# A change to a kernel

A Trainium2 kernel in raw Bass. Each change is traced through the code before it is run; then its result is given, and at the end why.

## The inputs

The reference program's inputs, by name, type and shape:

~~~text
x: float32 [6250, 64]
src: int32 [200000]
dst: int32 [200000]
edge_attr_8: float32 [200000, 8]
edge_attr_9: float32 [200000, 9]
L0_gnn_W_in: float32 [64, 64]
L0_gnn_b_in: float32 [64]
L0_gnn_W_l: float32 [3, 64, 128]
L0_gnn_b_l: float32 [3, 64]
L0_gnn_gamma_l: float32 [3, 64]
L0_gnn_beta_l: float32 [3, 64]
L1_gnn_W1: float32 [81, 128]
L1_gnn_b1: float32 [128]
L1_gnn_W2: float32 [128, 128]
L1_gnn_b2: float32 [128]
L1_gnn_W3: float32 [128, 64]
L1_gnn_b3: float32 [64]
L1_gnn_U1: float32 [128, 128]
L1_gnn_ub1: float32 [128]
L1_gnn_ln1_g: float32 [128]
L1_gnn_ln1_b: float32 [128]
L1_gnn_U2: float32 [128, 64]
L1_gnn_ub2: float32 [64]
L1_gnn_ln2_g: float32 [64]
L1_gnn_ln2_b: float32 [64]
L1_gnn_G: float32 [128, 64]
L1_gnn_gb: float32 [64]
~~~

## The kernel

This version passes the check below. Parts that the changes do not touch are left out, as marked.

~~~python
from contextlib import ExitStack
import concourse.bass as bass
from concourse import mybir
F32 = mybir.dt.float32
BF16 = mybir.dt.bfloat16
FP16 = mybir.dt.float16
I32 = mybir.dt.int32
U32 = mybir.dt.uint32
ALU = mybir.AluOpType
ACT = mybir.ActivationFunctionType
AX = mybir.AxisListType
P = 128
N_NODES, D, HID = 6250, 64, 128
N_EDGES, N_ATTR, LAYERS = 200000, 17, 3
J = -(-N_NODES // P)
NPAD = P * J
GT = 7
NG = J // GT
TB = 4
BE = TB * P
SLOTS = 4
BODY = SLOTS * BE
NB = -(-N_EDGES // BODY)
EPAD = NB * BODY
ET = EPAD // P
WD = 8
NW = NPAD // WD
WB = P // WD
WT = 3
WE = WT * P
GE = 32
EROWS = EPAD // GE - P // GE + 1
WG = 7
WQ = NW // WG
WCOLS = WD * J
WSLOTS = 4
QUAD = WSLOTS * WT
QUADS = WB // WSLOTS
RING = 4
BODIES = J // RING
PARTS = 3
MAX_WINDOW = WE - GE + 1
MAX_RANGE = 40.0
NORM_MAX = 8.0
LN_EPS = 1e-5
SUM_EPS = 1e-30
BIG = 1e30
DMA = 16
W_COLS, _at = {}, 0
for _name, _rows, _cols in [("w_l", 2 * D, LAYERS * D), ("w_in", D, D), ("W1x", D, HID), ("W1e", N_ATTR, HID),
                            ("W2", HID, HID), ("W3", HID, D), ("U1", 2 * D, HID), ("U2", HID, D), ("G", 2 * D, D),
                            ("b2", HID, 1), ("ln1_g", HID, 1), ("ln1_b", HID, 1)]:
    W_COLS[_name] = (_at, _rows, _cols)
    _at += _cols
W_TOTAL = _at
# ... lines 56 to 61 left out
V_TOTAL = _at
def build(nc, x_in, dst_in, prev_in, first_in, src_in, srcl_in, attr_in, w_in, v_in, out):
    with ExitStack() as ctx:
        def sb(name, shape, dt=F32):
            return ctx.enter_context(nc.sbuf_tensor(name, shape, dt))
        def sem(name):
            return ctx.enter_context(nc.semaphore(name))
        h_tab = nc.dram_tensor("h_tab", (NPAD, D), F32).ap()
        p_tab = nc.dram_tensor("p_tab", (NPAD, HID), F32).ap()
        scan_rows = nc.dram_tensor("scan_rows", (EPAD, P), F32).ap()
        drop_d = nc.dram_tensor("drop_d", (1, EPAD + BODY), F32).ap()
        keep_d = nc.dram_tensor("keep_d", (1, EPAD + BODY), F32).ap()
        edge_d = nc.dram_tensor("edge_d", (EPAD // GE, GE), I32).ap()
        edge_w = nc.dram_tensor("edge_w", (EROWS, P), I32).ap()
        count_d = nc.dram_tensor("count_d", (J, P, J * P), FP16).ap()
# ... lines 77 to 80 left out
        ones = sb("ones", [P, P])
# ... lines 82 to 92 left out
        stage = sb("stage", [P, 2, GT, P])
# ... lines 94 to 101 left out
        iota_w, iota_s = sb("iota_w", [P, WCOLS], FP16), sb("iota_s", [P, P, QUAD], BF16)
# ... lines 103 to 109 left out
        def carve(at, n, parts=P):
            return arena[0:parts, at:at + n]
# ... lines 112 to 122 left out
        NE = WG * WE
        win_edges = carve(16416, NE, WQ).bitcast(I32)
        iota_i = carve(16416 + NE, WCOLS).bitcast(I32)
        win_rows, win_end_rows = (carve(at, WG * P, WQ).bitcast(I32).rearrange("p (c e) -> p c e", c=WG)
                                  for at in (16416, 16416 + NE + WCOLS))
        win_upto = carve(0, WG * P, WQ).rearrange("p (c e) -> p c e", c=WG)
        key_a, key_b = carve(0, NE, WQ), carve(NE, NE, WQ)
        BLK = J * P
        blocks = carve(0, RING * BLK // 2).bitcast(FP16).rearrange("p (r a d) -> p r a d", r=RING, a=J)
        at = RING * BLK // 2
        keyT_a = carve(at, WT * NW).rearrange("p (i w) -> p i w", i=WT)
        keyT_b = carve(at + WT * NW, WT * NW // 2).bitcast(BF16).rearrange("p (w i) -> p w i", i=WT)
        hot_a = carve(at + 2 * WT * NW, WSLOTS * WT * WCOLS // 2).bitcast(BF16)\
            .rearrange("p (s i c) -> p s i c", s=WSLOTS, i=WT)
        hot_b = carve(at + 2 * WT * NW + WSLOTS * WT * WCOLS // 2, QUAD * P // 2).bitcast(BF16)\
            .rearrange("p (c n) -> p c n", n=QUAD), \
            carve(at + WT * NW + WT * NW // 2, QUAD * P // 2).bitcast(BF16).rearrange("p (c n) -> p c n", n=QUAD)
        first_parts = carve(2 * BLK // 2, J * PARTS * D // 2).bitcast(BF16).rearrange("p (a c) -> p a c", a=J)
        parts = carve(at, J * PARTS * D // 2).bitcast(BF16).rearrange("p (a c) -> p a c", a=J)
        ps = ctx.enter_context(nc.psum_tensor("ps", [P, 8, 512], F32))
        xT = [ps[:, k, :] for k in range(SLOTS)]
        back = [ps[:, SLOTS + k, :] for k in range(SLOTS)]
        def W(name):
            a, r, c = W_COLS[name]
            return weights[0:r, a:a + c]
        def V(name, a=0, n=None):
            s, c = V_COLS[name]
            return rowvec[:, s + a:s + a + (c if n is None else n)]
        dst_tiles = dst_in.rearrange("o (t e) -> (o t) e", e=P)
        loaded = sem("loaded")
        consts = sem("consts")
        ids_ready = sem("ids_ready")
        setup = sem("setup")
        masks_ready, masks_stored = sem("masks_ready"), sem("masks_stored")
        tile_known, tile_fetched = sem("tile_known"), sem("tile_fetched")
        end_known, start_summed, ends_known = (sem(n) for n in ("end_known", "start_summed", "ends_known"))
        pack_ready, pack_stored = sem("pack_ready"), sem("pack_stored")
        rows_stored = sem("rows_stored")
        edges_loaded = sem("edges_loaded")
        win_tile_known, win_fetched = sem("win_tile_known"), sem("win_fetched")
        win_end_known, win_end_fetched = sem("win_end_known"), sem("win_end_fetched")
        gate_scaled = sem("gate_scaled")
        nodes_ready, nodes_searched, degrees_ready = sem("nodes_ready"), sem("nodes_searched"), sem("degrees_ready")
        node_tiles = sem("node_tiles")
        gran_known, gran_fetched = sem("gran_known"), sem("gran_fetched")
        ext_ready, ext_turned, diag_ready, ext_spread, way_known = (sem(n) for n in (
            "ext_ready", "ext_turned", "diag_ready", "ext_spread", "way_known"))
        keys_ready, keys_turned, keys_copied = sem("keys_ready"), sem("keys_turned"), sem("keys_copied")
        hot_ready, win_counted, block_part, block_free, bank_free = (sem(n) for n in (
            "hot_ready", "win_counted", "block_part", "block_free", "bank_free"))
        src_hot_ready = sem("src_hot_ready")
        block_stored = [sem(f"block_stored{r}") for r in range(2)]
        block_loaded = [sem(f"block_loaded{r}") for r in range(RING)]
        exp_in, exp_done, parts_ready, block_used, sums_read = (sem(n) for n in (
            "exp_in", "exp_done", "parts_ready", "block_used", "sums_read"))
        floored, ln_done = sem("floored"), sem("ln_done")
        h_ready, h_stored, p_ready, p_stored = (sem(n) for n in ("h_ready", "h_stored", "p_ready", "p_stored"))
        x_ready, y_ready, y_stored = sem("x_ready"), sem("y_ready"), sem("y_stored")
        attr_loaded = [sem(f"attr_loaded{k}") for k in range(SLOTS)]
        class PassSems:
            def __init__(self, tag):
                self.idx_ready = sem(tag + "idx_ready")
                self.xt_done = sem(tag + "xt_done")
                self.scan_done = sem(tag + "scan_done")
                self.scan_carried = sem(tag + "scan_carried")
                self.back_done = sem(tag + "back_done")
                self.out_ready = sem(tag + "out_ready")
                self.out_free = sem(tag + "out_free")
                self.ends_fetched = sem(tag + "ends_fetched")
                self.gathered = [sem(f"{tag}gathered{k}") for k in range(SLOTS)]
                self.mask_loaded = [sem(f"{tag}mask_loaded{k}") for k in range(SLOTS)]
                self.stored = [sem(f"{tag}stored{k}") for k in range(SLOTS)]
        class LayerPassSems(PassSems):
            def __init__(self, tag):
                super().__init__(tag)
                self.top_done = sem(tag + "top_done")
                self.diff_done = sem(tag + "diff_done")
                self.fall_done = sem(tag + "fall_done")
                self.shift_done = sem(tag + "shift_done")
                self.decay_done = sem(tag + "decay_done")
                self.term_done = sem(tag + "term_done")
                self.top_carried = sem(tag + "top_carried")
        class MessagePassSems(PassSems):
            def __init__(self, tag):
                super().__init__(tag)
                self.silu1_done = sem(tag + "silu1_done")
                self.w2_done = sem(tag + "w2_done")
                self.silu2_done = sem(tag + "silu2_done")
        node_staged, node_turned, node_copied, node_product, node_used = (sem(n) for n in (
            "node_staged", "node_turned", "node_copied", "node_product", "node_used"))
        G_IN, G_LAYER = 0, NG
        G_TABLE, G_SUM, G_UPDATE, G_OUT = (NG * (1 + LAYERS + n) for n in range(4))
# ... lines 215 to 217 left out
        NORM_IN, NORM_L, NORM_P, NORM_U, NORM_O = 1, 2, 2 + LAYERS, 3 + LAYERS, 4 + LAYERS
# ... lines 219 to 221 left out
        LOADS = 5
        @block.sync
        def _(sp):
# ... lines 225 to 236 left out
            sp.wait_ge(pack_stored, DMA)
            sp.dma_start(edge_w, bass.AP(edge_d.tensor, 0, [[GE, EROWS], [1, P]])).then_inc(rows_stored, DMA)
            sp.wait_ge(masks_ready, 2)
            for m, t in ((drop_d, drop_l), (keep_d, keep_l)):
# ... lines 241 to 244 left out
            def store_h():
                sp.dma_start(h_tab.rearrange("(j p) d -> p j d", p=P), hbuf[:, :, :])\
                  .then_inc(h_stored, DMA)
            def store_rows(e, c, i):
                for k in range(SLOTS):
                    sp.wait_ge(e.out_ready, SLOTS * c + k + 1 + SLOTS)
                    sp.dma_start(scan_rows[bass.ds(i * BODY + k * BE, BE), :].rearrange("(t p) f -> p t f", p=P),
                                 outrow[:, k, :, :]).then_inc(e.stored[k], DMA)
                for k in range(SLOTS):
                    sp.wait_ge(e.stored[k], DMA * (c + 1))
                sp.sem_inc(e.out_free, 1)
            def by_edges():
                for k in range(SLOTS):
                    sp.dma_start(segmask[0:D, k, :], drop_d[:, k * BE:(k + 1) * BE].partition_broadcast(D))\
                      .then_inc(e0.mask_loaded[k], DMA)
                sp.wait_ge(h_ready, 1)
                store_h()
                with sp.Fori(0, LAYERS) as l:
                    with sp.Fori(0, NB) as i:
                        c = l * NB + i
                        for k in range(SLOTS):
                            sp.wait_ge(e0.fall_done, SLOTS * c + k + 1)
                            sp.dma_start(segmask[0:D, k, :],
                                         drop_d[:, bass.ds((i + 1) * BODY + k * BE, BE)].partition_broadcast(D))\
                              .then_inc(e0.mask_loaded[k], DMA)
                        store_rows(e0, c, i)
                    sp.wait_ge(h_ready, l + 2)
                    store_h()
                for k in range(SLOTS):
                    sp.wait_ge(e0.mask_loaded[k], DMA * (LAYERS * NB + 1))
            def by_counts():
                def store_block(j, r, n):
                    sp.wait_ge(block_part, (WB // 2) * (j + 1))
                    sp.dma_start(count_d[bass.ds(j, 1), :, :].rearrange("o p c -> (o p) c"),
                                 blocks[:, r, :, :].rearrange("p a d -> p (a d)")).then_inc(block_stored[r], DMA)
                    sp.wait_ge(block_stored[r], DMA * n)
                    sp.sem_inc(block_free, 1)
# ... lines 282 to 285 left out
                def load_block(l, j, r):
                    sp.wait_ge(block_used, l * J + j + 1)
                    sp.dma_start(blocks[:, r, :, :].rearrange("p a d -> p (a d)"),
                                 count_d[bass.ds(j, 1), :, :].rearrange("o p c -> (o p) c"))\
                      .then_inc(block_loaded[r], DMA)
# ... lines 291 to 330 left out
        def _(pool):
            for t in (ident, neg_ident, shift, wrap):
                pool.memset(t[:, :], 0.0).then_inc(consts, 1)
            pool.memset(ones[:, :], 1.0).then_inc(consts, 1)
            pool.iota(end_idx[:, :], [[P, J]], base=0, channel_multiplier=1).then_inc(ids_ready, 1)
            pool.iota(win_no[:, :], [[WQ, WG]], base=0, channel_multiplier=1).then_inc(ids_ready, 1)
            pool.iota(step_i[:, :], [[P // GE, WT]], base=0, channel_multiplier=0).then_inc(ids_ready, 1)
            pool.iota(iota_i[:, :], [[1, WCOLS]], base=0, channel_multiplier=0).then_inc(ids_ready, 1)
            pool.wait_ge(consts, 5)
            for t, fill, base, pattern in ((ident, 1.0, 0, [[-1, P]]), (neg_ident, -1.0, 0, [[-1, D]]),
# ... lines 341 to 362 left out
            for j in range(J):
                pool.indirect_dma_start(wide[:, j, :].bitcast(I32), None, dst_tiles,
                                        bass.IndirectOffsetOnAxis(ap=end_idx[:, j:j + 1].bitcast(U32), axis=0))\
                    .then_inc(tile_fetched, DMA)
            pool.wait_ge(gran_fetched, WG * WT * DMA)
            pool.wait_ge(tile_fetched, J * DMA)
            def gather(e, c, i, table, width):
                for k in range(SLOTS):
                    pool.wait_ge(e.xt_done, SLOTS * c + k + 1)
                    pool.tensor_copy(idx[:, k, :], src_all[:, bass.ds(i * (SLOTS * TB) + k * TB, TB)])\
                        .then_inc(e.idx_ready, 1)
                    pool.wait_ge(e.idx_ready, SLOTS * c + k + 1)
                    pool.sem_inc(alone["pool"], 1)
                    for t in range(TB):
                        pool.indirect_dma_start(rows[:, k, t, 0:width], None, table,
                                                bass.IndirectOffsetOnAxis(ap=idx[:, k, t:t + 1].bitcast(U32), axis=0))\
                            .then_inc(e.gathered[k], DMA)
            def fetch_ends(e):
                for j in range(J):
                    pool.indirect_dma_start(ends[:, j, :], None, scan_rows,
                                            bass.IndirectOffsetOnAxis(ap=end_idx[:, j:j + 1].bitcast(U32), axis=0))\
                        .then_inc(e.ends_fetched, DMA)
# ... lines 385 to 411 left out
            gain, bias = (V(n).unsqueeze(1).to_broadcast([P, J, D]) for n in ("ln2_g", "ln2_b"))
            pool.tensor_tensor(hbuf[:, :, :], ybuf[:, :, :], bias, ALU.mult).then_inc(gate_scaled, 1)
            pool.wait_ge(gate_scaled, 1)
            pool.tensor_tensor(ybuf[:, :, :], ybuf[:, :, :], gain, ALU.mult).then_inc(gate_scaled, 1)
            pool.tensor_tensor(hbuf[:, :, :], hbuf[:, :, :], xres[:, :, :], ALU.add).then_inc(gate_scaled, 1)
        @block.tensor
        def _(pe):
            def turn(n, s, width):
                pe.wait_ge(node_staged, n + 1)
                pe.wait_ge(node_copied, n + 1)
                pe.sem_inc(alone["pe"], 1)
                for t in range(GT):
                    last = pe.transpose(ps[0:width, 2 * s + t // TB, (t % TB) * P:(t % TB + 1) * P],
                                        stage[:, s, t, 0:width], ident[:, :])
                last.then_inc(node_turned, 1)
            def multiply(n, s, width, products, slots):
                pe.wait_ge(node_copied, n + 3)
                pe.wait_ge(node_used, n + 3 - slots)
                bank = 4 + 2 * s if slots == 2 else 4
                for w, cols in products:
                    per = 512 // cols
                    for t in range(GT):
                        last = pe.matmul(ps[:, bank + t // per, (t % per) * cols:(t % per + 1) * cols],
                                         stageT[0:width, s, t * P:(t + 1) * P], w, start=True, stop=True)
                    bank += 2
                last.then_inc(node_product, 1)
            def node_phase(n0, width, products, slots=2):
                turn(n0, 0, width)
                with pe.Fori(0, NG // 2) as i:
                    for s in range(2):
                        turn(n0 + 2 * i + s + 1, 1 - s, width)
                        multiply(n0 + 2 * i + s, s, width, products, slots)
                multiply(n0 + NG - 1, 0, width, products, slots)
# ... lines 445 to 451 left out
            def node_starts():
                pe.wait_ge(end_known, 1)
                pe.matmul(ps[:, 2, 0:J], shift[:, :], end_f[:, :], start=True, stop=False, skip_group_check=True)
                pe.matmul(ps[:, 2, 1:J], wrap[:, :], end_f[:, 0:J - 1], start=False, stop=True, skip_group_check=True)\
                  .then_inc(start_summed, 1)
            node_phase(G_IN, D, [(W("w_in"), D)])
            pe.wait_ge(ext_ready, 1)
            pe.transpose(ps[:, 0, 0:P], extreme[:, :], ident[:, :]).then_inc(ext_turned, 1)
            pe.wait_ge(diag_ready, 2)
            pe.matmul(ps[:, 1, 0:P], ones[:, :], diag[:, :], start=True, stop=True).then_inc(ext_spread, 1)
            pe.matmul(ps[:, 2, 0:1], ones[:, :], peak[:, 3:4], start=True, stop=True).then_inc(ext_spread, 1)
            def layer_product(l):
                node_phase(l * NG + G_LAYER, 2 * D, [(weights[:, bass.ds(l * D + W_COLS["w_l"][0], D)], D)])
            def by_edges():
                node_starts()
                pe.wait_ge(degrees_ready, 3)
                with pe.Fori(0, LAYERS) as l:
                    with pe.Fori(0, NB) as i:
                        c = l * NB + i
                        b = c * SLOTS
                        for k in range(SLOTS):
                            pe.wait_ge(e0.gathered[k], TB * DMA * (c + 1))
                            pe.wait_ge(e0.term_done, b + k + 1)
                            for t in range(TB):
                                last = pe.matmul(xT[k][0:D, t * P:(t + 1) * P], rows[:, k, t, 0:D], ident[:, :],
                                                 start=(t == 0), stop=(t == TB - 1), skip_group_check=True)
                            last.then_inc(e0.xt_done, 1)
                        for k in range(SLOTS):
                            pe.wait_ge(e0.top_done, b + k + 1)
                            pe.sem_inc(alone["pe"], 1)
                            pe.matmul(xT[k][0:D, :], neg_ident[:, :], top[:, k * BE + 1:(k + 1) * BE + 1],
                                      start=False, stop=True, skip_group_check=True).then_inc(e0.shift_done, 1)
                        for k in range(SLOTS):
                            pe.wait_ge(e0.scan_done, b + k + 1 + SLOTS)
                            pe.wait_ge(e0.out_ready, b + k + 1)
                            pe.sem_inc(alone["pe"], 1)
                            for t in range(TB):
                                o = k * BE + t * P + 1
                                pe.transpose(back[k][:, t * P:t * P + D], top[:, o:o + P], ident[0:D, 0:D])
                                last = pe.transpose(back[k][:, t * P + D:(t + 1) * P], scan[0:D, o:o + P], ident[0:D, 0:D])
                            last.then_inc(e0.back_done, 1)
                    layer_product(l)
            def by_counts():
                pe.wait_ge(keys_ready, 2)
                for n, (key, i) in enumerate((key, i) for key in (key_a, key_b) for i in range(WT)):
                    if n >= 2:
                        pe.wait_ge(keys_copied, 2 * (n - 1))
                    for g in range(WG):
                        last = pe.transpose(ps[:, 2 * (n % 2) + g // 4, (g % 4) * WQ:(g % 4 + 1) * WQ],
                                            key[:, g * WE + i * P:g * WE + (i + 1) * P], ident[0:WQ, 0:WQ])
                    last.then_inc(keys_turned, 1)
                def block_sums(j, r, rhs, a0=0, a1=J):
                    for a in range(a0, a1):
                        last = pe.matmul(ps[:, r % 2, 0:PARTS * D], blocks[:, r, a, :], rhs[:, a, :],
                                         start=(a == 0), stop=(a == J - 1), skip_group_check=True)
                    if a1 == J:
                        last.then_inc(block_used, 1)
                def count_windows(j, q):
                    pe.wait_ge(src_hot_ready, QUADS * j + q + 1)
                    for s in range(WSLOTS):
                        w = WB * j + WSLOTS * q + s
                        if s % 2 == 0:
                            pe.wait_ge(bank_free, (WB // 2) * j + (WSLOTS // 2) * q + s // 2 + 1)
                        pe.wait_ge(hot_ready, WT * (w + 1))
                        for i in range(WT):
                            last = pe.matmul(ps[:, 4 + s, 0:WCOLS], hot_b[q % 2][:, :, s * WT + i], hot_a[:, s, i, :],
                                             start=(i == 0), stop=(i == WT - 1))
                        last.then_inc(win_counted, 1)
                def first_sums_ready(j):
                    pe.wait_ge(block_part, (WB // 2) * (j + 1))
                    pe.wait_ge(sums_read, j + 1)
                def later_sums(l, j, r, n):
                    pe.wait_ge(sums_read, l * J + j + 1)
                    pe.wait_ge(block_loaded[r], DMA * n)
                    block_sums(j, r, parts)
                pe.sem_inc(block_used, RING)
                pe.sem_inc(win_counted, WSLOTS)
                for q in range(QUADS):
                    count_windows(0, q)
                pe.wait_ge(parts_ready, PARTS)
                with pe.Fori(0, J // 2) as i:
                    for r in range(2):
                        j = 2 * i + r
                        for q in range(QUADS):
                            count_windows(j + 1, q)
                            if q == 0:
                                first_sums_ready(j)
                            if q < QUADS - 1:
                                block_sums(j, r, first_parts, q * J // (QUADS - 1), (q + 1) * J // (QUADS - 1))
                first_sums_ready(J - 1)
                block_sums(J - 1, 0, first_parts)
# ... lines 543 to 560 left out
            with pe.Fori(0, NB) as i:
                b = i * SLOTS
                for k in range(SLOTS):
# ... lines 564 to 567 left out
                    for t in range(TB):
                        last = pe.matmul(xT[k][:, t * P:(t + 1) * P], rows[:, k, t, :], ident[:, :],
                                         start=False, stop=(t == TB - 1), skip_group_check=True)
                    last.then_inc(e1.xt_done, 1)
                for k in range(SLOTS):
                    pe.wait_ge(e1.silu1_done, b + k + 1)
                    pe.matmul(xT[k], W("W2"), bufA[:, k, :], start=True, stop=True).then_inc(e1.w2_done, 1)
                for k in range(SLOTS):
                    pe.wait_ge(e1.scan_done, b + k + 1 + SLOTS)
                    pe.wait_ge(e1.out_ready, b + k + 1)
                    for t in range(TB):
                        o = k * BE + t * P + 1
                        last = pe.transpose(back[k][:, t * P:(t + 1) * P], scan[:, o:o + P], ident[:, :])
                    last.then_inc(e1.back_done, 1)
            node_phase(G_SUM, HID, [(W("W3"), D)])
            node_phase(G_UPDATE, 2 * D, [(W("U1"), HID), (W("G"), D)], slots=1)
            node_phase(G_OUT, HID, [(W("U2"), D)])
        @block.scalar
        def _(act):
            def copy_turned(n, s, width, **func):
                act.wait_ge(node_turned, n + 1)
                act.wait_ge(node_product, n + 1)
                act.activation(stageT[0:width, s, :], ps[0:width, 2 * s:2 * s + 2, :].rearrange("p b c -> p (b c)")[:, 0:GT * P],
                               **(func or {"func": ACT.Copy})).then_inc(node_copied, 1)
            def node_phase(n0, width, **func):
                with act.Fori(0, NG // 2) as i:
                    for s in range(2):
                        copy_turned(n0 + 2 * i + s, s, width, **func)
                copy_turned(n0 + NG - 1, 0, width, **func)
            def sqrt(n):
                act.wait_ge(var_ready, n)
                act.activation(rstd[:, :], var[:, :], ACT.Sqrt).then_inc(sd_ready, 1)
            def copy_out(e, c):
                act.wait_ge(e.out_free, c + 1)
                for k in range(SLOTS):
                    act.wait_ge(e.back_done, c * SLOTS + k + 1 + SLOTS)
                    act.activation(outrow[:, k, :, :].rearrange("p t f -> p (t f)"), back[k], ACT.Copy)\
                        .then_inc(e.out_ready, 1)
# ... lines 606 to 613 left out
            def search(j):
                if j >= 4:
                    act.wait_ge(nodes_searched, j - 3)
                act.activation(junk[:, (j % 4) * ET:(j % 4 + 1) * ET], firsts, ACT.Sign, bias=after_node[:, j:j + 1],
                               accum_out=sign_sum[:, j:j + 1]).then_inc(nodes_searched, 1)
            BEFORE = 36
# ... lines 620 to 625 left out
            def layer_product(l):
                act.wait_ge(floored, l + 1)
                act.activation(ends[:, :, D:P], ends[:, :, D:P], ACT.Ln).then_inc(ln_done, 1)
                node_phase(l * NG + G_LAYER, 2 * D)
                sqrt(NORM_L + l)
            def by_edges():
                with act.Fori(0, LAYERS) as l:
                    with act.Fori(0, NB) as i:
                        c = l * NB + i
                        b = c * SLOTS
                        for k in range(SLOTS):
                            act.wait_ge(e0.fall_done, b + k + 1)
                            act.activation(bufA[0:D, k, :], bufA[0:D, k, :], ACT.Exp).then_inc(e0.decay_done, 1)
                            act.wait_ge(e0.shift_done, b + k + 1)
                            act.wait_ge(e0.scan_done, b + k + 1)
                            act.activation(bufB[0:D, k, :], xT[k][0:D, :], ACT.Exp).then_inc(e0.term_done, 1)
                        copy_out(e0, c)
                    layer_product(l)
            def by_counts():
                for n, (key, i) in enumerate((key, i) for key in (keyT_a, keyT_b.rearrange("p w i -> p i w")) for i in range(WT)):
                    act.wait_ge(keys_turned, n + 1)
                    for h, (g0, g1) in enumerate(((0, 4), (4, WG))):
                        act.activation(key[:, i, g0 * WQ:g1 * WQ], ps[:, 2 * (n % 2) + h, 0:(g1 - g0) * WQ], ACT.Copy)\
                            .then_inc(keys_copied, 1)
                act.sem_inc(block_free, 2)
                act.sem_inc(bank_free, WSLOTS // 2)
                def exponential(l):
                    act.wait_ge(exp_in, l + 1)
                    act.activation(ybuf[:, :, :], ybuf[:, :, :], ACT.Exp).then_inc(exp_done, 1)
                def fill_block(j, r):
                    act.wait_ge(block_free, j + 1)
                    act.wait_ge(block_used, j + RING - 1)
                    for m in range(WB // 2):
                        two = 4 + 2 * (m % 2)
                        act.wait_ge(win_counted, WB * j + 2 * (m + 1) + WSLOTS)
                        act.activation(blocks[:, r, :, 2 * m * WD:2 * (m + 1) * WD].rearrange("p a (w d) -> p a w d", w=2),
                                       ps[:, two:two + 2, 0:WCOLS].rearrange("p w (d a) -> p a w d", a=J), ACT.Copy)\
                            .then_inc(block_part, 1)
                        act.wait_ge(block_part, (WB // 2) * j + m + 1)
                        act.sem_inc(bank_free, 1)
                exponential(0)
                with act.Fori(0, J // 2) as i:
                    for r in range(2):
                        fill_block(2 * i + r, r)
                fill_block(J - 1, 0)
                layer_product(0)
                with act.Fori(0, LAYERS - 1) as m:
                    exponential(m + 1)
                    layer_product(m + 1)
            act.wait_ge(way_known, 1)
            counts = act.to_reg(act.value_load(use_counts[0:1, 0:1], min_val=0, max_val=1))
            with act.If_ne(counts, 0):
                by_counts()
            with act.Else():
                by_edges()
            sqrt(NORM_P)
            node_phase(G_TABLE, D)
            with act.Fori(0, NB) as i:
# ... lines 684 to 687 left out
                for k in range(SLOTS):
                    act.wait_ge(e1.w2_done, b + k + 1)
                    act.wait_ge(e1.scan_done, b + k + 1)
                    act.activation(bufB[:, k, :], xT[k], ACT.Silu, bias=W("b2")).then_inc(e1.silu2_done, 1)
                copy_out(e1, i)
            node_phase(G_SUM, HID)
# ... lines 694 to 696 left out
            sqrt(NORM_U)
            node_phase(G_OUT, HID, func=ACT.Silu, scale=W("ln1_g"), bias=W("ln1_b"))
            sqrt(NORM_O)
        @block.vector
        def _(dve):
            class Chain:
                def __init__(self, s, base=0):
                    self.s, self.base, self.n = s, base, 0
                def __call__(self, ins):
                    self.n += 1
                    ins.then_inc(self.s, 1)
                    dve.wait_ge(self.s, self.base + self.n)
            def per_node(a, n):
                return a.unsqueeze(2).to_broadcast([P, a.shape[1], n])
            def per_feature(a, reps):
                return a.unsqueeze(1).to_broadcast([P, reps, a.shape[1]])
            def center(link, a):
                r, n, width = a.shape
                m = var[0:r, 0:n]
                link(dve.tensor_reduce(m, a, AX.X, ALU.add))
                link(dve.tensor_scalar(m, m, 1.0 / width, None, ALU.mult))
                link(dve.tensor_tensor(a, a, m.unsqueeze(2).to_broadcast([r, n, width]), ALU.subtract))
            def subtract_mean(link, v, width):
                link(dve.tensor_reduce(mean[:, :], v, AX.X, ALU.add))
                link(dve.tensor_scalar(mean[:, :], mean[:, :], 1.0 / width, None, ALU.mult))
                link(dve.tensor_tensor(v, v, per_node(mean[:, :], width), ALU.subtract))
            def inverse_deviation(link, n, v, tmp, width):
                link(dve.tensor_tensor(tmp, v, v, ALU.mult))
                link(dve.tensor_reduce(var[:, :], tmp, AX.X, ALU.add))
                dve.tensor_scalar(var[:, :], var[:, :], 1.0 / width, LN_EPS, ALU.mult, ALU.add).then_inc(var_ready, 1)
                dve.wait_ge(sd_ready, n)
                link(dve.reciprocal(rstd[:, :], rstd[:, :]))
            def scale_by_rstd(link, v, width):
                link(dve.tensor_tensor(v, v, per_node(rstd[:, :], width), ALU.mult))
            def group(buf, g):
                return buf[:, bass.ds(g * GT, GT), :]
            def product(bank, cols):
                return ps[:, bank:bank + 2, :].rearrange("p b c -> p (b c)")[:, 0:GT * cols]\
                    .rearrange("p (t c) -> p t c", c=cols)
            def node_phase(n0, stage_group, use_group):
                def restage(g, s):
                    dve.wait_ge(node_turned, n0 + g - 1)
                    stage_in(g, s)
                def use(g, s):
                    dve.wait_ge(node_product, n0 + g + 3)
                    use_group(g, s).then_inc(node_used, 1)
                def stage_in(g, s):
                    stage_group(g, s).then_inc(node_staged, 1)
                stage_in(0, 0)
                stage_in(1, 1)
                with dve.Fori(0, (NG - 3) // 2) as i:
                    for s in range(2):
                        restage(2 * i + s + 2, s)
                        use(2 * i + s, s)
                restage(NG - 1, 0)
                use(NG - 3, 0)
                use(NG - 2, 1)
                use(NG - 1, 0)
                dve.wait_ge(node_used, n0 + NG + 2)
                dve.sem_inc(alone["dve"], 1)
# ... lines 757 to 775 left out
            def search_tiles(a):
                for c in range(a, a + WG):
                    link(dve.tensor_scalar(junk, firsts, win_last[:, c:c + 1], 0.0, ALU.is_le, ALU.add,
                                           accum_out=win_tile[:, c:c + 1]))
                link(dve.tensor_scalar(win_tile[:, a:a + WG], win_tile[:, a:a + WG], -1.0, 0.0, ALU.add, ALU.max))
                return dve.tensor_copy(win_int[:, a:a + WG], win_tile[:, a:a + WG])
            def search_edges(a, tile_rows):
                to = win_edge[0:WQ, a:a + WG]
                link(dve.tensor_tensor(win_upto, tile_rows, win_last[0:WQ, a:a + WG].unsqueeze(2).to_broadcast([WQ, WG, P]), ALU.is_le))
                link(dve.tensor_reduce(to, win_upto, AX.X, ALU.add))
                link(dve.scalar_tensor_tensor(to, win_tile[0:WQ, a:a + WG], float(P), to, ALU.mult, ALU.add))
# ... lines 787 to 805 left out
            link(dve.scalar_tensor_tensor(bound[:, :], V("gamma"), -1.0, V("gamma"), ALU.mult, ALU.max))
            babs = stage[:, 0, 0:LAYERS, 0:D]
            beta = V("beta").rearrange("p (l d) -> p l d", l=LAYERS)
            by_layer = bound[:, :].rearrange("p (l d) -> p l d", l=LAYERS)
# ... lines 810 to 813 left out
            link(dve.tensor_reduce(peak[:, 1:2], bound[:, :], AX.X, ALU.max))
            link(dve.tensor_scalar(peak[:, 1:2], peak[:, 1:2], 0.5 * MAX_RANGE, None, ALU.is_gt))
            in_link = Chain(chain["in"])
            dve.wait_ge(masks_stored, 6 * DMA)
            in_link(dve.tensor_copy(ybuf[:, :, :], xres[:, :, :]))
            subtract_mean(in_link, ybuf[:, :, :], D)
            inverse_deviation(in_link, NORM_IN, ybuf[:, :, :], carve(0, J * D).rearrange("p (j d) -> p j d", j=J), D)
            node_phase(G_IN, lambda g, s: dve.tensor_tensor(stage[:, s, :, 0:D], group(ybuf, g),
                                                            per_node(rstd[:, bass.ds(g * GT, GT)], D), ALU.mult),
                       lambda g, s: dve.tensor_tensor(group(hbuf, g), product(4 + 2 * s, D), per_feature(V("b_in"), GT), ALU.add))
            dve.sem_inc(h_ready, 1)
# ... lines 825 to 828 left out
            link(dve.tensor_scalar(peak[0:WQ, 0:1], peak[0:WQ, 0:1], float(MAX_WINDOW), None, ALU.is_gt))
            link(dve.tensor_tensor(peak[:, 3:4], peak[:, 0:1], peak[:, 1:2], ALU.add))
            def node_ends():
                link = Chain(degrees_ready)
                dve.wait_ge(tile_fetched, J * DMA)
                link(dve.tensor_tensor(wide[:, :, :], wide[:, :, :].bitcast(I32), per_node(node_no[:, :], P), ALU.is_le))
                link(dve.tensor_reduce(var[:, :], wide[:, :, :], AX.X, ALU.add))
                dve.scalar_tensor_tensor(end_f[:, :], end_tile[:, :], float(P), var[:, :], ALU.mult, ALU.add).then_inc(end_known, 1)
                dve.wait_ge(end_known, 1)
                link(dve.tensor_scalar(var[:, :], end_f[:, :], -1.0, 0.0, ALU.add, ALU.max))
                dve.tensor_copy(end_idx[:, :], var[:, :]).then_inc(ends_known, 1)
                dve.wait_ge(start_summed, 1)
                link(dve.tensor_copy(start_f[:, :], ps[:, 2, 0:J]))
                link(dve.tensor_tensor(degree[:, :], end_f[:, :], start_f[:, :], ALU.subtract))
                link(dve.tensor_scalar(has[:, :], degree[:, :], 1.0, None, ALU.min))
            link = Chain(chain["way"])
            byf = hbuf[:, :, :].rearrange("p j d -> p d j")
            link(dve.tensor_reduce(extreme[:, 0:D], byf, AX.X, ALU.max))
            link(dve.tensor_reduce(extreme[:, D:2 * D], byf, AX.X, ALU.min))
            dve.tensor_scalar(extreme[:, D:2 * D], extreme[:, D:2 * D], -1.0, None, ALU.mult).then_inc(ext_ready, 1)
            dve.wait_ge(ext_turned, 1)
            link(dve.tensor_reduce(rstd[:, 0:1], ps[:, 0, 0:P], AX.X, ALU.max))
            dve.tensor_scalar(diag[:, :], ident[:, :], rstd[:, 0:1], None, ALU.mult).then_inc(diag_ready, 2)
            dve.wait_ge(ext_spread, 2)
            link(dve.tensor_copy(diag[:, :], ps[:, 1, 0:2 * D]))
            link(dve.tensor_copy(shift_c[:, :], diag[:, 0:D]))
            link(dve.tensor_tensor(diag[:, 0:D], diag[:, 0:D], diag[:, D:2 * D], ALU.add))
            link(dve.tensor_reduce(rstd[:, 0:1], diag[:, 0:D], AX.X, ALU.max))
            link(dve.tensor_scalar(rstd[:, 0:1], rstd[:, 0:1], MAX_RANGE, None, ALU.is_le))
            link(dve.tensor_scalar(rstd[:, 1:2], ps[:, 2, 0:1], 0.0, None, ALU.is_equal))
            link(dve.tensor_tensor(rstd[:, 0:1], rstd[:, 0:1], rstd[:, 1:2], ALU.mult))
            dve.tensor_copy(use_counts[:, :], rstd[:, 0:1]).then_inc(way_known, 1)
            dve.wait_ge(way_known, 1)
            tile_link = Chain(node_tiles)
            dve.wait_ge(nodes_searched, J)
            tile_link(dve.tensor_scalar(mean[:, :], sign_sum[:, :], -0.5, ET / 2 - 1.0, ALU.mult, ALU.add))
# ... lines 865 to 869 left out
            def layer_tail(l):
                link = Chain(chain["l"], l * LAYER_LINKS)
                bias = rowvec[:, bass.ds(l * D + V_COLS["b_l"][0], D)]
                def stage_group(g, s):
                    dve.tensor_copy(stage[:, s, :, 0:D], group(hbuf, g))
                    return dve.tensor_copy(stage[:, s, :, D:2 * D], group(ends, g)[:, :, 0:D])
                node_phase(l * NG + G_LAYER, stage_group,
# ... lines 877 to 888 left out
            def by_edges():
                node_ends()
                dve.memset(top[:, 0:1], 0.0).then_inc(e0.top_carried, 1)
                dve.memset(scan[:, 0:1], 0.0).then_inc(e0.scan_carried, 1)
                with dve.Fori(0, LAYERS) as l:
                    with dve.Fori(0, NB) as i:
                        c = l * NB + i
                        b = c * SLOTS
                        for k in range(SLOTS):
                            lo, hi = k * BE, (k + 1) * BE
                            mask, fall = segmask[0:D, k, :], bufA[0:D, k, :]
                            dve.wait_ge(e0.xt_done, b + k + 1 + SLOTS)
                            dve.wait_ge(e0.mask_loaded[k], DMA * (c + 1))
                            dve.wait_ge(e0.back_done, b + k + 1)
                            if k == 0:
                                dve.wait_ge(e0.top_carried, c + 1)
                            else:
                                dve.wait_ge(e0.top_done, b + k)
                            dve.tensor_tensor_scan(top[:, lo + 1:hi + 1], mask, xT[k][0:D, :], top[:, lo:lo + 1],
                                                   ALU.add, ALU.max).then_inc(e0.top_done, 1)
                            dve.wait_ge(e0.top_done, b + k + 1)
                            dve.wait_ge(e0.scan_done, b + k + 1)
                            dve.tensor_tensor(fall, top[:, lo:hi], top[:, lo + 1:hi + 1], ALU.subtract).then_inc(e0.diff_done, 1)
                            dve.wait_ge(e0.diff_done, b + k + 1)
                            dve.tensor_tensor(fall, fall, mask, ALU.add).then_inc(e0.fall_done, 1)
                        dve.tensor_copy(top[:, 0:1], top[:, BODY:BODY + 1]).then_inc(e0.top_carried, 1)
                        for k in range(SLOTS):
                            lo, hi = k * BE, (k + 1) * BE
                            dve.wait_ge(e0.decay_done, b + k + 1)
                            dve.wait_ge(e0.term_done, b + k + 1 + SLOTS)
                            if k == 0:
                                dve.wait_ge(e0.scan_carried, c + 1)
                            else:
                                dve.wait_ge(e0.scan_done, b + k + SLOTS)
                            dve.tensor_tensor_scan(scan[0:D, lo + 1:hi + 1], bufA[0:D, k, :], bufB[0:D, k, :],
                                                   scan[0:D, lo:lo + 1], ALU.mult, ALU.add).then_inc(e0.scan_done, 1)
                        dve.wait_ge(e0.scan_done, b + SLOTS + SLOTS)
                        dve.tensor_copy(scan[0:D, 0:1], scan[0:D, BODY:BODY + 1]).then_inc(e0.scan_carried, 1)
                    link = Chain(chain["agg"], 2 * l)
                    dve.wait_ge(e0.ends_fetched, (l + 1) * (J * DMA))
                    dve.tensor_scalar(ends[:, :, D:P], ends[:, :, D:P], SUM_EPS, None, ALU.max).then_inc(floored, 1)
                    dve.wait_ge(ln_done, l + 1)
                    link(dve.tensor_tensor(ends[:, :, 0:D], ends[:, :, 0:D], ends[:, :, D:P], ALU.add))
                    link(dve.tensor_tensor(ends[:, :, 0:D], ends[:, :, 0:D], per_node(has[:, :], D), ALU.mult))
                    dve.sem_inc(alone["dve"], 1)
                    layer_tail(l)
                dve.wait_ge(h_stored, DMA * (LAYERS + 1))
            def by_counts():
                dve.wait_ge(gran_fetched, WG * WT * DMA)
                link = Chain(chain["way"], WAY_LINKS)
                ka, kb = key_a.bitcast(I32), key_b.bitcast(I32)
# ... lines 940 to 946 left out
                def make_parts(l, out):
                    link = Chain(chain["exp"], 2 * l)
                    dve.tensor_tensor(ybuf[:, :, :], hbuf[:, :, :], per_feature(shift_c[:, :], J), ALU.subtract).then_inc(exp_in, 1)
                    dve.wait_ge(exp_done, l + 1)
                    for n in range(PARTS):
                        part = out[:, :, n * D:(n + 1) * D]
                        dve.tensor_copy(part, ybuf[:, :, :]).then_inc(parts_ready, 1)
                        if n < PARTS - 1:
                            dve.wait_ge(parts_ready, PARTS * l + n + 1)
                            link(dve.tensor_tensor(ybuf[:, :, :], ybuf[:, :, :], part, ALU.subtract))
                def read_sums(l, j, r):
                    dve.wait_ge(block_used, l * J + j + 1 + RING)
                    dve.tensor_reduce(ends[:, bass.ds(j, 1), D:P].rearrange("p o d -> p (o d)"),
                                      ps[:, r % 2, 0:PARTS * D].rearrange("p (n d) -> p d n", n=PARTS), AX.X, ALU.add)\
                        .then_inc(sums_read, 1)
                def aggregate(l):
                    link = Chain(chain["agg"], 3 * l)
                    dve.wait_ge(sums_read, J * (l + 1) + 2)
                    dve.tensor_scalar(ends[:, :, D:P], ends[:, :, D:P], SUM_EPS, None, ALU.max).then_inc(floored, 1)
                    dve.wait_ge(ln_done, l + 1)
                    link(dve.tensor_tensor(ends[:, :, 0:D], ends[:, :, D:P], per_feature(shift_c[:, :], J), ALU.add))
                    link(dve.tensor_tensor(ends[:, :, 0:D], ends[:, :, 0:D], per_node(has[:, :], D), ALU.mult))
                    link(dve.scalar_tensor_tensor(shift_c[:, :], shift_c[:, :], 0.5, bound[:, bass.ds(l * D, D)], ALU.mult, ALU.add))
                    dve.sem_inc(alone["dve"], 1)
                def one_hots(j):
                    for q in range(QUADS):
                        for s in range(WSLOTS):
                            w = WB * j + WSLOTS * q + s
                            if s % 2 == 0:
                                dve.wait_ge(win_counted, w + 2)
                            if s == 0:
                                keys = keyT_b[:, bass.ds(w, WSLOTS), :].rearrange("p w i -> p (w i)")
                                dve.tensor_tensor(hot_b[q % 2], iota_s[:, :, :], keys.unsqueeze(1).to_broadcast([P, P, QUAD]),
                                                  ALU.is_equal).then_inc(src_hot_ready, 1)
                            for t in range(WT):
                                dve.tensor_scalar(hot_a[:, s, t, :], iota_w[:, :], keyT_a[:, t, bass.ds(w, 1)], None, ALU.is_equal)\
                                    .then_inc(hot_ready, 1)
                dve.wait_ge(keys_copied, 4 * WT)
                make_parts(0, first_parts)
                dve.sem_inc(sums_read, 2)
                one_hots(0)
                with dve.Fori(0, J // 2) as i:
                    for r in range(2):
                        one_hots(2 * i + r + 1)
                        read_sums(0, 2 * i + r, r)
                node_ends()
                read_sums(0, J - 1, 0)
# ... lines 994 to 1049 left out
            def stage_group(g, s):
                dve.tensor_copy(stage[:, s, :, 0:D], group(hbuf, g))
                return dve.tensor_copy(stage[:, s, :, D:2 * D], group(ybuf, g))
            def use_group(g, s):
                dve.tensor_tensor(group(wide, g), product(4, HID), per_feature(V("ub1"), GT), ALU.add)
                return dve.tensor_tensor(group(ybuf, g), product(6, D), per_feature(V("gb"), GT), ALU.add)
# ... lines 1056 to 1069 left out
LAYER_LINKS = 7
WAY_LINKS = 10
def kernel(**inputs):
# ... lines 1073 to 1103 left out
    args = [nc.dram_tensor(n, t.shape, mybir.dt.from_np(t.dtype), kind="ExternalInput").ap() for n, t in arrays.items()]
    out = nc.dram_tensor("out", (P, J, D), F32, kind="ExternalOutput").ap()
# ... lines 1106 to 1109 left out
~~~

## The check

Each version is built for the chip and then run in the instruction-level simulator with its race detector on. The run must end, and the outputs must be finite and agree with the reference within bounds. A version can fail by a data race, a semaphore race, a deadlock, NaN or inf, wrong values, a read of memory that it has not written, or a refusal by the build. The simulator fills memory that was never written with NaN and refuses most reads of bytes that still belong to an earlier tile. The race detector takes semaphore waits and drains, with what follows from them, as order. Queue order serves between TensorE's matmuls and transposes, except in the row-tile case below; on another engine it does not order a compute instruction's write after an earlier compute instruction's read, whatever the distance. It also counts as data races, when nothing orders them, two engines on one PSUM bank and 32-partition quadrant, reads included; two matmuls from different row tiles of one tiling mode into one bank and quadrant; and two Pool instructions in which different Q7 cores both read or both write the same 16 partitions, the cores being counted from each operand's start partition. A wait on an engine's compute instruction covers its earlier compute instructions. Most reads of SBUF or PSUM bytes last written under another tensor's name are refused, padding included.

## Change 1, to the kernel above

~~~diff
--- before.py
+++ after.py
@@ -35,6 +35,8 @@
 WCOLS = WD * J
 WSLOTS = 4
 QUAD = WSLOTS * WT
+ACT_TILE = WT - 1
+DVE_HOTS = QUAD - WSLOTS // 2
 QUADS = WB // WSLOTS
 RING = 4
 BODIES = J // RING
@@ -137,6 +139,8 @@
         hot_b = carve(at + 2 * WT * NW + WSLOTS * WT * WCOLS // 2, QUAD * P // 2).bitcast(BF16)\
             .rearrange("p (c n) -> p c n", n=QUAD), \
             carve(at + WT * NW + WT * NW // 2, QUAD * P // 2).bitcast(BF16).rearrange("p (c n) -> p c n", n=QUAD)
+        squares = stage[:, :, :, :].rearrange("p s t f -> p (s t f)")[:, 0:WCOLS].bitcast(BF16)\
+            .rearrange("p (s c) -> p s c", s=2)
         first_parts = carve(2 * BLK // 2, J * PARTS * D // 2).bitcast(BF16).rearrange("p (a c) -> p a c", a=J)
         parts = carve(at, J * PARTS * D // 2).bitcast(BF16).rearrange("p (a c) -> p a c", a=J)
         ps = ctx.enter_context(nc.psum_tensor("ps", [P, 8, 512], F32))
@@ -163,14 +167,14 @@
         win_end_known, win_end_fetched = sem("win_end_known"), sem("win_end_fetched")
         gate_scaled = sem("gate_scaled")
         nodes_ready, nodes_searched, degrees_ready = sem("nodes_ready"), sem("nodes_searched"), sem("degrees_ready")
-        node_tiles = sem("node_tiles")
+        node_tiles, starts_read = sem("node_tiles"), sem("starts_read")
         gran_known, gran_fetched = sem("gran_known"), sem("gran_fetched")
         ext_ready, ext_turned, diag_ready, ext_spread, way_known = (sem(n) for n in (
             "ext_ready", "ext_turned", "diag_ready", "ext_spread", "way_known"))
         keys_ready, keys_turned, keys_copied = sem("keys_ready"), sem("keys_turned"), sem("keys_copied")
         hot_ready, win_counted, block_part, block_free, bank_free = (sem(n) for n in (
             "hot_ready", "win_counted", "block_part", "block_free", "bank_free"))
-        src_hot_ready = sem("src_hot_ready")
+        src_hot_ready, act_hot_ready, square_ready = (sem(n) for n in ("src_hot_ready", "act_hot_ready", "square_ready"))
         block_stored = [sem(f"block_stored{r}") for r in range(2)]
         block_loaded = [sem(f"block_loaded{r}") for r in range(RING)]
         exp_in, exp_done, parts_ready, block_used, sums_read = (sem(n) for n in (
@@ -464,7 +468,7 @@
                 node_phase(l * NG + G_LAYER, 2 * D, [(weights[:, bass.ds(l * D + W_COLS["w_l"][0], D)], D)])
             def by_edges():
                 node_starts()
-                pe.wait_ge(degrees_ready, 3)
+                pe.wait_ge(starts_read, 1)
                 with pe.Fori(0, LAYERS) as l:
                     with pe.Fori(0, NB) as i:
                         c = l * NB + i
@@ -512,7 +516,9 @@
                         w = WB * j + WSLOTS * q + s
                         if s % 2 == 0:
                             pe.wait_ge(bank_free, (WB // 2) * j + (WSLOTS // 2) * q + s // 2 + 1)
-                        pe.wait_ge(hot_ready, WT * (w + 1))
+                        pe.wait_ge(hot_ready, DVE_HOTS * (QUADS * j + q) + WT * (s + 1) - (s + 1) // 2)
+                        if s % 2 == 1:
+                            pe.wait_ge(act_hot_ready, (WB // 2) * j + (WSLOTS // 2) * q + s // 2 + 1)
                         for i in range(WT):
                             last = pe.matmul(ps[:, 4 + s, 0:WCOLS], hot_b[q % 2][:, :, s * WT + i], hot_a[:, s, i, :],
                                              start=(i == 0), stop=(i == WT - 1))
@@ -652,7 +658,7 @@
                 def exponential(l):
                     act.wait_ge(exp_in, l + 1)
                     act.activation(ybuf[:, :, :], ybuf[:, :, :], ACT.Exp).then_inc(exp_done, 1)
-                def fill_block(j, r):
+                def fill_block(j, r, last=False):
                     act.wait_ge(block_free, j + 1)
                     act.wait_ge(block_used, j + RING - 1)
                     for m in range(WB // 2):
@@ -663,11 +669,23 @@
                             .then_inc(block_part, 1)
                         act.wait_ge(block_part, (WB // 2) * j + m + 1)
                         act.sem_inc(bank_free, 1)
+                        if not last or m < WB // 2 - 2:
+                            one_hot((WB // 2) * j + m + 2, m % 2)
+                def one_hot(n, slot):
+                    s = 2 * slot + 1
+                    act.wait_ge(win_counted, 2 * n + 2)
+                    act.activation(squares[:, slot, :], iota_w[:, :], ACT.Square, scale=-1.0,
+                                   bias=keyT_a[:, ACT_TILE, bass.ds(2 * n + 1, 1)]).then_inc(square_ready, 1)
+                    act.wait_ge(square_ready, n + 1)
+                    act.activation(hot_a[:, s, ACT_TILE, :], squares[:, slot, :], ACT.Relu, scale=-1.0, bias=ones[:, 0:1])\
+                        .then_inc(act_hot_ready, 1)
                 exponential(0)
+                one_hot(0, 0)
+                one_hot(1, 1)
                 with act.Fori(0, J // 2) as i:
                     for r in range(2):
                         fill_block(2 * i + r, r)
-                fill_block(J - 1, 0)
+                fill_block(J - 1, 0, last=True)
                 layer_product(0)
                 with act.Fori(0, LAYERS - 1) as m:
                     exponential(m + 1)
@@ -838,7 +856,8 @@
                 link(dve.tensor_scalar(var[:, :], end_f[:, :], -1.0, 0.0, ALU.add, ALU.max))
                 dve.tensor_copy(end_idx[:, :], var[:, :]).then_inc(ends_known, 1)
                 dve.wait_ge(start_summed, 1)
-                link(dve.tensor_copy(start_f[:, :], ps[:, 2, 0:J]))
+                dve.tensor_copy(start_f[:, :], ps[:, 2, 0:J]).then_inc(starts_read, 1)
+                dve.wait_ge(starts_read, 1)
                 link(dve.tensor_tensor(degree[:, :], end_f[:, :], start_f[:, :], ALU.subtract))
                 link(dve.tensor_scalar(has[:, :], degree[:, :], 1.0, None, ALU.min))
             link = Chain(chain["way"])
@@ -978,7 +997,7 @@
                                 keys = keyT_b[:, bass.ds(w, WSLOTS), :].rearrange("p w i -> p (w i)")
                                 dve.tensor_tensor(hot_b[q % 2], iota_s[:, :, :], keys.unsqueeze(1).to_broadcast([P, P, QUAD]),
                                                   ALU.is_equal).then_inc(src_hot_ready, 1)
-                            for t in range(WT):
+                            for t in range(WT if s % 2 == 0 else ACT_TILE):
                                 dve.tensor_scalar(hot_a[:, s, t, :], iota_w[:, :], keyT_a[:, t, bass.ds(w, 1)], None, ALU.is_equal)\
                                     .then_inc(hot_ready, 1)
                 dve.wait_ge(keys_copied, 4 * WT)
~~~

### Trace

1. The diff, in order.
- Constants: WT=3 and QUAD=12 give ACT_TILE=2 and DVE_HOTS=10. J=49, WCOLS=392, NW=784, WB=16, QUADS=4.
- `squares`: a bf16 view [P,2,392] of the first 392 fp32 columns of `stage`.
- New semaphores: `starts_read`, `act_hot_ready`, `square_ready`.
- PE `by_edges` waits for `starts_read` ≥ 1 instead of `degrees_ready` ≥ 3.
- PE `count_windows` has a new `hot_ready` threshold, and an `act_hot_ready` wait for odd s.
- ACT gains `one_hot`, called twice before the blocks and then inside `fill_block`; `last=True` trims the final calls.
- DVE `node_ends`: the `start_f` copy leaves the chain and increments `starts_read`.
- DVE `one_hots` writes t=0,1 only for odd s.

2. Do the DVE counts match? Per quad DVE makes 3+2+3+2=10 increments. The PE formula `WT * (s + 1) - (s + 1) // 2` gives 3, 5, 8, 10 for s=0..3. The base is 10·(4j+q). At j=48, q=3, s=3 it asks 10·195+10=1960, and DVE makes 49·4·10=1960. The counts are equal.

3. Do the ACT counts and windows match? PE asks 8j+2q+s//2+1, which is n+1 with n=8j+2q+s//2 and window w=2n+1. ACT calls n=0 (slot 0, s=1, w=1) and n=1 (slot 1, s=3, w=3). Then `one_hot((WB // 2) * j + m + 2, m % 2)` gives n=2 with s=1, w=5, and w mod 4=1 as required. A middle case, j=20, m=7, gives n=169, slot 1, w=339, and 339 mod 4=3. In the last block j=48, m runs 0..5 for new tiles: n=386..391. The last w is 783, the final column of keyT_a. The total is 392 increments and PE's last request is 392.

4. Can ACT, PE and DVE block each other? `one_hot` waits for `win_counted` ≥ 2n+2. With n=8j+m+2 that is 16j+2m+6, exactly what `fill_block` already waited for (16j+2(m+1)+4). So the new wait never adds blocking. For n=0 and 1 it needs 2 and 4, given by `pe.sem_inc(win_counted, WSLOTS)`. PE pair n needs tile n, made just after copy n−2, which also gives the `bank_free` n+1 that PE requires: start value 2 plus n−1 copies. Across a block edge, tiles 8j+8 and 8j+9 come in m=6 and m=7 of block j, before `fill_block(j+1)` waits for `block_free` or `block_used`. PE's `count_windows(j+1, 0)` needs just those two, and `first_sums_ready(j)` follows it, so block j can be completed. Quad 1 of block j+1 needs `fill_block(j+1)` to start: `block_used` ≥ j+4 means sums through j−1, issued in the preceding step. At the start, block 0 needs `block_used` ≥ 3 (PE gave 4) and `block_free` ≥ 1 (ACT gave 2). PE waits for `parts_ready` only after block 0's windows. No cycle appears.

5. Is the rewrite of hot_a ordered after PE's read? Tile n overwrites the slot of window 2n−3. That window's completion makes `win_counted` equal 4+(2n−2)=2n+2, the value ACT waits for. For n=2 the value is 6: window 1 is counted. DVE's addresses are disjoint from ACT's, since it skips t=2 for odd s; its own wait w+2 is unchanged and frees both slots of a pair. PE's read of the ACT tile follows the `act_hot_ready` wait, and that increment is on the Relu itself.

6. Can Square n overwrite `squares[slot]` while Relu n−2 still reads it? ACT queue order does not count here. Relu n−2 increments `act_hot_ready` to n−1; PE waits for n−1 before window 2n−3; that window brings `win_counted` to 2n+2; Square n waits for 2n+2. The chain closes it. Relu's read after Square is closed by `act.wait_ge(square_ready, n + 1)`, n being called in order 0,1,2....

7. Is keyT_a safe for ACT to read? ACT wrote it with twelve Copies. No direct ACT wait on `keys_copied` is printed. Yet `exponential(0)` waits for `exp_in` ≥ 1, and DVE issues that instruction after `dve.wait_ge(keys_copied, 4 * WT)`, 12. All twelve are complete. keyT_a spans 784 written columns: 4·112+3·112.

8. What lay under hot_a at ACT's first write? hot_a starts at 12544+4704=17248. ACT's tiles lie at 18228..18424 and 19404..19600. The first overlaps win_edges (16416..19104), the second iota_i (19104..19496) and win_end_rows (19496 on). DVE's key work on these precedes its `exp_in` instruction, and a wait on it covers earlier DVE instructions. The code converting iota_i to iota_w is left out. DVE previously wrote the same bytes and read iota_w with only `parts_ready`, `exp_done`, `win_counted` and its own chain between `exp_in` and there, so no Pool order is lost through ACT taking its order from `exp_in`.

9. Is `stage` free? It was last read by PE's G_IN transposes; ACT itself waited on `node_turned` for those. The printed DVE use of it as `babs` is before `exp_in`. The next writer is the layer staging in `node_phase`, after `dve.wait_ge(ln_done, l + 1)`, whose ACT instruction follows every Relu; the PE waits on `act_hot_ready` together with `read_sums` also prove them done. Both view and tensor have the name "stage". 392 fp32 columns fit in 1792, and the layer phase rewrites all 128 columns of each staged tile before the transpose. `parts` later overlays keyT_a, but DVE writes it after `ln_done`.

10. Is the arithmetic a one-hot? Square gives (key−iota)²; equality gives 0, any other integer gap gives at least 1. bf16 rounding keeps 0 and 1 and cannot bring larger values below 1. Relu(1−square) gives 1 or 0. The Trainium skill's "ScalarE: Activation LUTs" has the affine part applied in fp32 before the function and names relu in every table set; it gives square a budget of 1 ULP, which bf16 rounding absorbs near 1. Could a sentinel key overflow or be fractional? The key computation is partly left out; it starts from I32 views, and int32 magnitudes squared remain near 4e18, finite. No printed line shows BIG or a fraction there.

11. Operands: a [P,1] fp32 pointer bias, immediate scale −1.0, fp16 or bf16 input in SBUF, bf16 output in SBUF. These are ordinary ScalarE operands. `ones` was read by PE for `ext_spread`, which reaches ACT through `way_known`, so its memset is older. No PSUM bank is newly touched.

12. `starts_read`: the old third `degrees_ready` increment came from the `var` scalar op, ahead of the `ps[:, 2, 0:J]` copy. The new wait is on that copy, before PE writes bank 2 as xT[2]. DVE reaches it through `start_summed`, which PE increments beforehand, so no cycle. `degrees_ready` now ends at 5 instead of 6. The chain's own waits follow its count; the only printed foreign wait was replaced. A left-out one cannot be judged.

13. Weighing: no fault follows from the printed lines. The riskiest access is Square overwriting `squares` after Relu n−2, closed by `act.wait_ge(win_counted, 2 * n + 2)` with PE's `act_hot_ready` wait. The residue is the unseen key values and unseen `degrees_ready` waits. The forecast is a pass.

Verdict before the run: it passes the check (chance of passing: 88 in 100).

### Result

The version passed the check.

## Why change 1 passed

A near version failed with a data race:

~~~text
PsumBankConflict: PSUM bank conflict (core 0): PE WRITE(ps) and the earlier DVE READ(ps) both use PSUM bank 2, partitions 0-31, and nothing orders them: the earlier instruction is DVE instruction #120 and engine PE is only synchronized with DVE instructions through #119.
Prior Instruction I-5465 : DVE TensorCopy wait:S[start_summed]>=1 out=[dt.float32@start_f_set:[[49, 128], [1, 49]]] in=[dt.float32@ps_set+1024:[[4096, 128], [1, 49]]]  update:S[degrees_ready]++1
[cut]
~~~

From that version to this one (the hunks that bear on the fault; 7 others are left out):

~~~diff
--- before.py
+++ after.py
@@ -41,5 +43,5 @@
 PARTS = 3
 MAX_WINDOW = WE - GE + 1
-MAX_RANGE = 1e-6
+MAX_RANGE = 40.0
 NORM_MAX = 8.0
 LN_EPS = 1e-5
@@ -164,5 +168,5 @@
         gate_scaled = sem("gate_scaled")
         nodes_ready, nodes_searched, degrees_ready = sem("nodes_ready"), sem("nodes_searched"), sem("degrees_ready")
-        node_tiles = sem("node_tiles")
+        node_tiles, starts_read = sem("node_tiles"), sem("starts_read")
         gran_known, gran_fetched = sem("gran_known"), sem("gran_fetched")
         ext_ready, ext_turned, diag_ready, ext_spread, way_known = (sem(n) for n in (
@@ -465,5 +469,5 @@
             def by_edges():
                 node_starts()
-                pe.wait_ge(degrees_ready, 3)
+                pe.wait_ge(starts_read, 1)
                 with pe.Fori(0, LAYERS) as l:
                     with pe.Fori(0, NB) as i:
@@ -839,5 +857,6 @@
                 dve.tensor_copy(end_idx[:, :], var[:, :]).then_inc(ends_known, 1)
                 dve.wait_ge(start_summed, 1)
-                link(dve.tensor_copy(start_f[:, :], ps[:, 2, 0:J]))
+                dve.tensor_copy(start_f[:, :], ps[:, 2, 0:J]).then_inc(starts_read, 1)
+                dve.wait_ge(starts_read, 1)
                 link(dve.tensor_tensor(degree[:, :], end_f[:, :], start_f[:, :], ALU.subtract))
                 link(dve.tensor_scalar(has[:, :], degree[:, :], 1.0, None, ALU.min))
~~~

The easiest place to break is PSUM bank 2. DVE's `dve.tensor_copy(start_f[:, :], ps[:, 2, 0:J])` reads it, then PE's edge loop writes it again as `xT[2]`. In `node_ends` the increments of `degrees_ready` are the `is_le`, the reduce and the `var` scalar op, so the value is 3 before that copy. The old `pe.wait_ge(degrees_ready, 3)` therefore leaves the copy uncovered. The message names this copy, instruction #120, still with `update:S[degrees_ready]++1`, and says PE is synchronized only through #119. The PE write is not named; likely it is the first matmul into `xT[2]`.

Here the copy carries `.then_inc(starts_read, 1)` and PE runs `pe.wait_ge(starts_read, 1)` first. The rule comes from the message and the PSUM page: two engines on one bank and 32-partition quadrant need an order, reads included.

The starting kernel has the old wait too and passes. With `MAX_RANGE = 40.0` its data likely goes to `by_counts`; the near version's `1e-6` sent it to `by_edges`. So the repaired wait is likely not run in this version, and the code alone supports it. On the `by_counts` side, the ACT one-hots hold through `act.wait_ge(win_counted, 2 * n + 2)` and PE's `act_hot_ready` wait.

On a chip. No chip run of this version is shown, and a pass in the simulator leaves that open.

The trace in hindsight. The forecast was right. Step 12 decided the place where the near version failed: it saw that the third `degrees_ready` increment came "ahead of the `ps[:, 2, 0:J]` copy" and that `starts_read` sits on the copy. Steps 4 to 6 close the new ACT work; their values 16j+2m+6, 2n+2 and n−1 recount correctly.

Step 7 is false in "ACT wrote it with twelve Copies": `keyT_a` receives six, WT=3 times two; the other six fill `keyT_b`. The wait for 12 covers both.

Step 13 ranked `squares` as riskiest, while the recorded fault was bank 2. Steps 8, 10 and 12 touch left-out lines: the `iota_i` conversion, the key values, other `degrees_ready` waits. The pass settles those doubts only for the branch that ran.

To carry over. When another engine reuses a PSUM bank after a read, check that its wait covers the reading instruction itself and not only an earlier step of a shared chain; do this for the branch the test data skips as well.
